# A change to a kernel

A Trainium2 kernel in Tile. Each change is traced through the code before it is run; then its result is given, and at the end why.

## The inputs

From the reference program:

~~~python
kernel_name = 'mk_conv_preact_d2_conv_nhwc128_61e03d'
~~~

The reference program's inputs, by name, type and shape:

~~~text
x: float32 [32, 56, 56, 128]
L0_conv_rpb_table: float32 [169, 4]
L0_conv_w_qkv: float32 [384, 128]
L0_conv_w_proj: float32 [128, 128]
L0_conv_b_proj: float32 [128]
L1_conv_w0: float32 [128, 128, 32]
L1_conv_w1: float32 [128, 128, 32]
L1_conv_W1: float32 [128, 512]
L1_conv_b1: float32 [512]
L1_conv_W2: float32 [512, 128]
L1_conv_b2: float32 [128]
~~~

## The kernel

This version passes the check below. Parts that the changes do not touch are left out, as marked.

~~~python
from contextlib import ExitStack
import numpy as np
import concourse.bass as bass
import concourse.tile as tile
from concourse import mybir
from concourse.masks import make_identity
from concourse._compat import with_exitstack
F32 = mybir.dt.float32
AF = mybir.ActivationFunctionType
ALU = mybir.AluOpType
AX = mybir.AxisListType
P = 128
S = 56
C = 128
WS = 7
SS = 3
SE = S + SS
NH = 4
HD = C // NH
WT = WS * WS
NWR = S // WS
RT = WS * S
NT = S * S
NM = 32
FF = 512
NF = FF // P
TC = 2 * S
NCH = NT // TC
NG = NT // (8 * S)
GT = 8 * S
NL = 4 * S
JP = 64
HB = 512
HALVES = (slice(0, P // 2), slice(P // 2, P))
SQRT_S = float(np.sqrt(float(S)))
QS = HD ** (-0.5)
FF_GROUPS = (HB, HB, HB, HB, HB, 320, 256)
FF_AT = (8, 9, 10, 12, 13, 14, 15)
KB = 32
CONV_BEGIN = NWR + 3
# ... lines 41 to 61 left out
):
    nc = tc.nc
    NB = x.shape[0]
    const = ctx.enter_context(tc.tile_pool(name="const", bufs=1))
    big = ctx.enter_context(tc.tile_pool(name="big", bufs=1))
    work = ctx.enter_context(tc.tile_pool(name="work", bufs=2))
    small = ctx.enter_context(tc.tile_pool(name="small", bufs=2))
    psum = ctx.enter_context(tc.tile_pool(name="psum", bufs=2, space=bass.MemoryType.PSUM))
    dram = ctx.enter_context(tc.tile_pool(name="dram", bufs=2, space=bass.MemoryType.DRAM))
    def bank(tag, bufs):
        return psum.tile([P, HB], F32, tag=tag, name=tag, bufs=bufs)
    def attn_bank():
        return bank("pa", 4)
    def conv_bank():
        return bank("pc", 4)
    def chunks_of(t, b, n0, n1):
        tok = t[b].rearrange("h w c -> (h w) c")
        wrap = (S - SS) // 2
        if n0 < wrap:
            e = min(n1, wrap)
            part = tok[SS * S + n0 * TC : SS * S + e * TC].rearrange("(n p) c -> p n c", p=TC)
            yield n0, e, slice(0, TC), part
        if n0 <= wrap < n1:
            yield wrap, wrap + 1, slice(0, S), t[b, S - 1].unsqueeze(1)
            yield wrap, wrap + 1, slice(S, TC), t[b, 0].unsqueeze(1)
        if n1 > wrap + 1:
            a = max(n0, wrap + 1)
            t0 = (2 * a + SS) % S * S
            part = tok[t0 : t0 + (n1 - a) * TC].rearrange("(n p) c -> p n c", p=TC)
            yield a, n1, slice(0, TC), part
    def halved(dst, lhsT, rhs, start=True, stop=True):
        for p in range(0, dst.shape[0], P // 2):
            ps = slice(p, min(p + P // 2, dst.shape[0]))
            nc.tensor.matmul(dst[ps], lhsT=lhsT[:, ps], rhs=rhs, start=start, stop=stop)
    def load_part(t, b, k):
        h = NCH // 2
        for a, e, p, src in chunks_of(x, b, k * h, (k + 1) * h):
            nc.sync.dma_start(t[p, a:e], src)
    def load_image(b, parts=2):
        t = big.tile([TC, NCH, C], F32, tag="xl", name="xl", bufs=2)
        for k in range(parts):
            load_part(t, b, k)
        return t
    xls = {0: load_image(0)}
    FIRST = ("gavg", "wqkv", "bproj")
    def const_load(shape, src, name):
        t = const.tile(shape, F32, tag=name, name=name)
        (nc.scalar if name in FIRST else nc.sync).dma_start(t, src)
        return t
    ident = const.tile([P, P], F32, tag="ident", name="ident")
    make_identity(nc, ident)
    ident_x = const.tile([TC, 2, SE], F32, tag="ident_x", name="ident_x")
    for r in range(2):
        nc.vector.tensor_copy(ident_x[:, r, :S], ident[:TC, r * S : (r + 1) * S])
        nc.vector.tensor_copy(ident_x[:, r, S:], ident[:TC, r * S : r * S + SS])
    gavg = const_load([P, P], group_avg, "gavg")
    wqkv = const_load([P, 3 * C], w_qkv_t, "wqkv")
    wproj = const_load([P, C], w_proj_t, "wproj")
    bproj = const_load([TC, C], b_proj.partition_broadcast(TC), "bproj")
    rpb = work.tile([P, 4, C], F32, tag="zT", name="rpb").rearrange("p n c -> p (n c)")
    rpb = rpb[:, : NH * WT].rearrange("p (h y x) -> p h y x", h=NH, y=WS)
    nc.vector.memset(rpb, 0.0)
    span = 2 * WS - 1
    with nc.allow_non_contiguous_dma(reason="relative position bias, once"):
        cols = work.tile([P, 4, C], F32, tag="zT", name="rpb_cols").rearrange("p n c -> p (n c)")
        cols = cols[:WS, : NH * span * WS].rearrange("p (h y x) -> p h y x", h=NH, y=span)
        for ix in range(WS):
            src = bass.AP(
                rpb_rev.tensor, rpb_rev.offset + WS - 1 - ix, [[span, NH * span], [1, WS]]
            )
            (nc.scalar if ix % 2 else nc.sync).dma_start(
# ... lines 133 to 139 left out
    mask_sb = work.tile([P, 4, C], F32, tag="res", name="mask").rearrange("p n c -> p (n c)")
# ... lines 141 to 143 left out
        rows = slice(hh * JP, hh * JP + WT)
        for k, src in enumerate((shift_mask[:, 0, 0:WT], shift_mask[:, 2, JP : JP + WT])):
            nc.sync.dma_start(mask_sb[rows, :, k], src.rearrange("r p j -> p r j"))
    NP = NWR // 2
    bm = const.tile([P, 2, 2, NP, 2, WT], F32, tag="bm", name="bm")
    nc.gpsimd.memset(bm, 0.0)
    rpb_f = rpb.rearrange("p (t u) y x -> p t u (y x)", u=2)
    def bias_and_mask(engine, r, t, half):
        rows = slice(half * JP, half * JP + WT)
        for k, p0, p1 in ((0, 0, NP - half), (1, NP - half, NP)):
            for p in range(p0, p1):
                engine.tensor_tensor(
                    bm[rows, r, t, p],
                    rpb_f[rows, t],
                    mask_sb[rows, r, k].unsqueeze(1).to_broadcast([WT, 2, WT]),
                    ALU.add,
                )
    for t in range(2):
        for half in range(2):
            bias_and_mask(nc.vector, 0, t, half)
    dct_w = const_load([TC, 2 * NM], dct, "dct_w")
    dct_h = const.tile([TC, 2 * NM], F32, tag="dct_h", name="dct_h")
# ... lines 166 to 168 left out
    idctw = const.tile([P, 2 * S], F32, tag="idctw", name="idctw")
    idcth = const.tile([P, S, 2], F32, tag="idcth", name="idcth")
    def back_weights(li):
        if li == 0:
            nc.gpsimd.memset(idctw, 0.0)
            nc.gpsimd.memset(idcth, 0.0)
        with nc.allow_non_contiguous_dma(reason="constant, once"):
            for blk in range(4 * li, 4 * li + 4):
                ls = slice(blk * NM // 2, (blk + 1) * NM // 2)
                modes = slice(blk // 2 * NM + blk % 2, (blk // 2 + 1) * NM, 2)
                nc.sync.dma_start(idctw[ls], idct_w[modes, li * 2 * S : (li + 1) * 2 * S])
                src = idct_h.rearrange("p (h r) -> p h r", r=4)[modes, :, 2 * li : 2 * li + 2]
                nc.sync.dma_start(idcth[ls, : S - SS], src[:, SS:])
                nc.sync.dma_start(idcth[ls, S - SS :], src[:, :SS])
    w1sb = const.tile([P, NM, C], F32, tag="w1sb", name="w1sb")
    w0sb = const.tile([P, NM, C], F32, tag="w0sb", name="w0sb")
    def mix_weights(k):
        dst, src = ((w1sb, w1), (w0sb, w0))[k // 4]
        m = slice(k % 4 * NM // 4, (k % 4 + 1) * NM // 4)
        nc.gpsimd.memset(dst[:, m.start, :1], 0.0)
        nc.sync.dma_start(dst[:, m], src[:, m])
    wff1 = const.tile([P, FF], F32, tag="wff1", name="wff1")
    b1sb = const.tile([P, NF], F32, tag="b1sb", name="b1sb")
    wff2 = const.tile([P, NF, C], F32, tag="wff2", name="wff2")
    b2sb = const.tile([P, C], F32, tag="b2sb", name="b2sb")
    def ff_weights():
        nc.sync.dma_start(wff1, W1)
        nc.sync.dma_start(b1sb, b1.rearrange("(f p) -> p f", p=P))
        nc.sync.dma_start(wff2, W2.rearrange("(f p) o -> p f o", p=P))
        nc.sync.dma_start(b2sb, b2.partition_broadcast(P))
    mhalf = const.tile([P, 1], F32, tag="mhalf", name="mhalf")
    nc.gpsimd.memset(mhalf, -0.5)
    gmean = const.tile([TC, P], F32, tag="gmean", name="gmean")
    nc.gpsimd.memset(gmean, 1.0 / (4 * NT))
    k_sb = big.tile([P, 2, NWR, WT], F32, tag="k", name="k")
    heads = const.tile([P, 2], F32, tag="heads", name="heads")
    nc.vector.memset(heads, 0.0)
    for h in range(NH):
        nc.vector.memset(heads[h * HD : (h + 1) * HD, h % 2 : h % 2 + 1], 1.0)
    q_sb = big.tile([P, RT + JP - WT], F32, tag="q", name="q")
    nc.gpsimd.memset(q_sb, 0.0)
    v_sb = [big.tile([P, NP, C], F32, tag=f"v{i}", name=f"v{i}") for i in range(3)]
    a_sb = [big.tile([P, NH, NP, WT], F32, tag=f"a{i}", name=f"a{i}") for i in range(2)]
    own_sb = big.tile([P, 2, NH * NP, KB], F32, tag="own_blocks", name="own_blocks")
    off_sb = big.tile([P, 2, NH * NP, KB], F32, tag="off_blocks", name="off_blocks")
    nc.gpsimd.memset(own_sb, 0.0)
    nc.gpsimd.memset(off_sb, 0.0)
    class Image:
        pass
    def image_begin(b):
        im = Image()
        im.b = b
        im.half = b not in xls
        im.x = load_image(b, 1) if im.half else xls.pop(b)
        im.xw, im.eT = {}, {}
        im.st = small.tile([P, NWR, 6], F32, tag="st0", name="st0", bufs=2)
        im.part = small.tile([TC, 2, C // 4, NWR], F32, tag="part", name="part", bufs=1)
        im.scr = dram.tile([S, S, C], F32, tag="scr", name="scr", bufs=2)
        return im
    def image_groups(im, i):
        pt = [conv_bank() if i % 4 else attn_bank() for _ in range(2)]
        pts = [
            p[:, : n * S].rearrange("p (j r s) -> p j r s", r=n, s=WS) for p, n in zip(pt, (8, 6))
        ]
        for c in range(7):
            nc.tensor.transpose(
                pts[c // 4][:, :, 2 * (c % 4) : 2 * (c % 4) + 2],
                im.x[:, WS * i // 2 + c],
                ident_x[:, :, SS:].rearrange("p r (j s) -> p j r s", s=WS),
            )
        for k in range(2):
            im.xw[i + k] = big.tile([P, RT + JP - WT], F32, tag="xw", name="xw", bufs=10)
            nc.gpsimd.memset(im.xw[i + k][:, RT:], 0.0)
            xw = im.xw[i + k][:, :RT]
            dst = xw.rearrange("p (j r s) -> p j r s", r=WS, s=WS)
            if k:
                nc.scalar.copy(dst[:, :, 0], pts[0][:, :, WS])
                nc.scalar.copy(
                    dst[:, :, 1:].rearrange("p j r s -> p j (r s)"),
                    pts[1].rearrange("p j r s -> p j (r s)"),
                )
            else:
                nc.scalar.copy(
                    dst.rearrange("p j r s -> p j (r s)"),
                    pts[0][:, :, :WS].rearrange("p j r s -> p j (r s)"),
                )
            nc.vector.bn_stats(im.st[:, i + k], xw)
        if im.b > 1:
            image_bias(im, i)
    def image_bias(im, i):
        n0, n1 = WS * i // 2, WS * (i + 2) // 2
        for a, e in ((n0, n0 + 4), (n0 + 4, n1)):
            piece = im.x[:, a:e]
            nc.gpsimd.tensor_tensor(
                piece, piece, bproj.unsqueeze(1).to_broadcast([TC, e - a, C]), ALU.add
            )
    stat = const.tile([P, C // 4], F32, tag="stat", name="stat")
    nc.vector.memset(stat, 0.0)
    def image_norm(im):
        GR = C // 16
        def average(out, src):
            sums = small.tile([P, GR], F32, tag="gsums", name="gsums", bufs=2)
            nc.vector.tensor_reduce(
                sums, src.rearrange("p (g c) -> p g c", c=4), axis=AX.X, op=ALU.add
            )
            nc.vector.tensor_scalar(
                out.rearrange("p (g c) -> p g c", c=4),
                sums.unsqueeze(2).to_broadcast([P, GR, 4]),
                0.25,
                None,
                ALU.mult,
            )
        yield
        nc.vector.bn_aggr(stat[:, 0:2], im.st)
        turned = small.tile([P, 32], F32, tag="turned", name="turned", bufs=2)
        nc.vector.transpose(turned, stat)
        mean = small.tile([P, 2, 32], F32, tag="gmeans", name="gmeans", bufs=2)
        average(mean[:, 0], turned)
        nc.vector.tensor_tensor(turned, turned, mean[:, 0], ALU.subtract)
        nc.vector.tensor_tensor(turned, turned, turned, ALU.mult)
        average(mean[:, 1], turned)
        back = small.tile([P, 2, 32], F32, tag="back", name="back", bufs=2)
        nc.vector.transpose(
            back.rearrange("p k c -> p (k c)"), mean.rearrange("p k c -> p (k c)")
        )
        gm = back[:, 0, 0:1]
        nc.vector.tensor_scalar(im.xw[0][:, RT : RT + 1], gm, -1.0, None, ALU.mult)
        ve = small.tile([P, 1], F32, tag="ve", name="ve")
        nc.vector.scalar_tensor_tensor(
            out=ve, in0=back[:, 0, 1:2], scalar=1e-5, in1=back[:, 1, 0:1], op0=ALU.add, op1=ALU.add
        )
        rstd = small.tile([P, 1], F32, tag="rstd0", name="rstd0")
        nc.gpsimd.tensor_tensor(rstd, ve, mhalf, ALU.pow)
        im.w = work.tile([P, 3 * C], F32, tag="wn", name="wn")
        im.bias = small.tile([P, 5], F32, tag="bqkv", name="bqkv")
        yield
        nb = small.tile([P, 1], F32, tag="nb0", name="nb0")
        nc.vector.scalar_tensor_tensor(
            out=nb, in0=gm, scalar=-1.0, in1=rstd, op0=ALU.mult, op1=ALU.mult
        )
        nc.scalar.mul(im.w, wqkv, rstd)
        yield
        pb = attn_bank()
        halved(pb[:, 0:1], wqkv[:, 2 * C :], nb)
        nc.vector.tensor_copy(im.bias[:, 2:3], pb[:, 0:1])
        yield
    def attn_qk(im, i, first):
        n = RT if i else RT + 1
        q, src = q_sb, im.xw[i][:, :n]
        pq = attn_bank()
        halved(pq[:, :n], im.w[:, 0:C], src)
        if i == 0:
            nc.scalar.mul(im.bias[:, 0:1], pq[:, RT:n], QS)
        nc.scalar.activation(
            q[:, :RT], pq[:, :RT], AF.Identity, bias=im.bias[:, 0:1], scale=QS
        )
        pk = attn_bank()
        halved(pk[:, :n], im.w[:, C : 2 * C], src)
        if i == 0:
            for u in range(2):
                nc.scalar.mul(im.bias[:, 3 + u : 4 + u], pk[:, RT:n], heads[:, u : u + 1])
        pk3 = pk[:, :RT].rearrange("p (w j) -> p w j", j=WT)
        nc.scalar.activation(
            k_sb[:, 0], pk3, AF.Identity, bias=im.bias[:, 3:4], scale=heads[:, 0:1]
        )
        if first:
            nc.scalar.activation(
                k_sb[:, 1], pk3, AF.Identity, bias=im.bias[:, 4:5], scale=heads[:, 1:2]
            )
        else:
            nc.vector.tensor_scalar(
                k_sb[:, 1], pk3, heads[:, 1:2], im.bias[:, 4:5], ALU.mult, ALU.add
            )
    def attn_v(im, i, r):
        pv = attn_bank()
        for w in range(NWR):
            hs = HALVES[w % 2]
            j = w // 2
            nc.tensor.matmul(
                pv[hs, j * C : (j + 1) * C],
                lhsT=im.xw[i][:, w * WT : w * WT + JP],
                rhs=im.w[:, 2 * C : 3 * C],
                start=True,
                stop=True,
            )
        nc.scalar.copy(v_sb[r % 3].rearrange("j p c -> j (p c)"), pv)
    def attn_scores(im, i, r):
        q, a = q_sb, a_sb[r % 2]
        ps = [attn_bank(), attn_bank()]
        for pr in range(NP):
            for hp in range(2):
                cs = HALVES[hp]
                for e in range(2):
                    w = 2 * pr + e
                    nc.tensor.matmul(
                        ps[hp][HALVES[e], pr * 2 * WT : (pr + 1) * 2 * WT],
                        lhsT=q[cs, w * WT : w * WT + JP],
# ... lines 366 to 376 left out
    def attn_max(r):
        a3 = a_sb[r % 2].rearrange("p t w j -> p (t w) j")
        mx = small.tile([P, 2 * NWR], F32, tag="mx", name="mx")
        nc.vector.tensor_reduce(mx, a3, axis=AX.X, op=ALU.max)
        nc.gpsimd.tensor_tensor(
            a3, a3, mx.unsqueeze(2).to_broadcast([P, 2 * NWR, WT]), ALU.subtract
        )
    def attn_exp(r):
        a2 = a_sb[r % 2].rearrange("p t w j -> p (t w j)")
        nc.scalar.activation(a2, a2, AF.Exp)
    def attn_divide(r, turn):
        a3 = a_sb[r % 2].rearrange("p t w j -> p (t w) j")
        sm = small.tile([P, 2 * NWR], F32, tag="sm", name="sm")
        nc.vector.tensor_reduce(sm, a3, axis=AX.X, op=ALU.add)
        rs = small.tile([P, 2 * NWR], F32, tag="rs", name="rs")
        nc.vector.reciprocal(rs, sm)
        turn()
        for dst in (off_sb, own_sb):
            for k, (j0, n) in enumerate(((0, KB), (KB, WT - KB))):
                nc.gpsimd.tensor_tensor(
                    dst[:, k, :, :n],
                    a3[:, :, j0 : j0 + n],
                    rs.unsqueeze(2).to_broadcast([P, 2 * NWR, n]),
                    ALU.mult,
                )
        for p in range(0, P, JP):
            lo, hi = slice(p, p + KB), slice(p + KB, p + JP)
            nc.sync.dma_start(own_sb[lo, 1], off_sb[hi, 0])
            nc.sync.dma_start(own_sb[hi, 0], off_sb[lo, 1])
    def attn_transpose(im, i):
        eT = work.tile([P, NH * NP, JP], F32, tag="eT", name="eT")
        nc.vector.transpose(eT.rearrange("p t (k j) -> p k t j", k=2), own_sb)
        im.eT[i] = eT
    def attn_values(im, i, r):
        v = v_sb[r % 3]
        po = [attn_bank(), attn_bank()]
        HALF = RT // 2
        po4 = [p[:, :HALF].rearrange("p (r n s) -> p n r s", r=WS, s=WS) for p in po]
        eT = im.eT.pop(i)
        for pr in range(NP):
            for h in range(NH):
                for u in range(2):
                    ks = slice(u * JP, u * JP + WT)
                    nc.tensor.matmul(
                        po4[u][h * HD : (h + 1) * HD, pr],
                        lhsT=v[ks, pr, h * HD : (h + 1) * HD],
                        rhs=eT[ks, h * NP + pr, :WT],
                        start=True,
                        stop=True,
                    )
        if i % 2 == 0:
            im.oT = work.tile([P, 2 * RT], F32, tag="oT", name="oT")
        oT = im.oT
        oTr = oT[:, i % 2 * RT : (i % 2 + 1) * RT].rearrange("p (r x) -> p r x", x=S)
        for u in range(2):
            src = po[u][:, :HALF].rearrange("p (r f x) -> p r f x", r=WS, f=NP)
            n = NP - u
            dst = bass.AP(
                oTr.tensor,
                oTr[:, :, SS + u * WS :].offset,
                [oTr.ap[0], [S, WS], [2 * WS, n], [1, WS]],
            )
            parts = [(dst, src[:, :, :n])]
            if u:
                parts += [
                    (oTr[:, :, S - WS + SS :], src[:, :, n, : WS - SS]),
                    (oTr[:, :, 0:SS], src[:, :, n, WS - SS :]),
                ]
            for d, f in parts:
                if u:
                    nc.vector.tensor_scalar(d, f, im.bias[:, 2:3], None, ALU.add)
                else:
                    nc.scalar.activation(d, f, AF.Identity, bias=im.bias[:, 2:3])
    def attn_project(im, i):
        oT = im.oT
        n0, n1 = WS * i // 2, WS * (i + 1) // 2
        base = i // 2 * WS
        pp = attn_bank()
        for n in range(n0, n1):
            halved(
                pp[:TC, (n - n0) * C : (n - n0 + 1) * C],
                oT[:, (n - base) * TC : (n - base + 1) * TC],
                wproj,
            )
        piece = im.x[:, n0:n1]
        nc.vector.tensor_tensor(
            piece,
            pp[:TC, : (n1 - n0) * C].rearrange("p (n c) -> p n c", c=C),
            piece,
            ALU.add,
        )
        nc.sync.dma_start(
            im.scr[2 * n0 : 2 * n1].rearrange("(n r) w c -> (r w) n c", r=2), piece
        )
    def attn_sums(im, i):
        n0, n1 = WS * i // 2, WS * (i + 1) // 2
        piece = im.x[:, n0:n1]
        nc.vector.tensor_reduce(
            im.part[:, 0, :, i],
            piece.rearrange("p n (g c) -> p g n c", c=4),
            axis=AX.XY,
            op=ALU.add,
        )
        yield
        sq = work.tile([P, 4, C], F32, tag="z", name="sq", bufs=3)[:TC, : n1 - n0]
        nc.scalar.activation(sq, piece, AF.Square)
        nc.vector.tensor_reduce(
            im.part[:, 1, :, i],
            sq.rearrange("p n (g c) -> p g n c", c=4),
            axis=AX.XY,
            op=ALU.add,
        )
        yield
    def fourier_stats(im):
        tot = small.tile([TC, 2, C // 4], F32, tag="tot", name="tot")
        nc.vector.tensor_reduce(
            tot.rearrange("p k g -> p (k g)"),
            im.part.rearrange("p k g i -> p (k g) i")[:, :, : NWR - 1],
            axis=AX.X,
            op=ALU.add,
        )
        yield
        pg = attn_bank()
        rows = (tot, im.part[:, :, :, NWR - 1])
        for k, t in enumerate(rows):
            t = t.rearrange("p k g -> p (k g)")
            halved(pg[:, : C // 2], gmean, t, start=(k == 0), stop=(k == 1))
        own = small.tile([P, 2, C // 4], F32, tag="own", name="own", bufs=1)
        nc.vector.scalar_tensor_tensor(
            out=own,
            in0=pg[:, : C // 2].rearrange("p (k g) -> p k g", k=2),
            scalar=4.0,
            in1=gavg.rearrange("p (g c) -> p g c", c=4)[:, :, 0]
            .unsqueeze(1)
            .to_broadcast([P, 2, C // 4]),
            op0=ALU.mult,
            op1=ALU.mult,
        )
        ms = small.tile([P, 2], F32, tag="ms", name="ms")
        nc.vector.tensor_reduce(ms, own, axis=AX.X, op=ALU.add)
        nm2 = small.tile([P, 1], F32, tag="nm2", name="nm2")
        nc.vector.scalar_tensor_tensor(
            out=nm2, in0=ms[:, 0:1], scalar=-1.0, in1=ms[:, 0:1], op0=ALU.mult, op1=ALU.mult
        )
        ve = small.tile([P, 1], F32, tag="ve1", name="ve1")
        nc.vector.scalar_tensor_tensor(
            out=ve, in0=nm2, scalar=1e-5, in1=ms[:, 1:2], op0=ALU.add, op1=ALU.add
        )
        rstd = small.tile([P, 1], F32, tag="rstd1", name="rstd1")
        nc.gpsimd.tensor_tensor(rstd, ve, mhalf, ALU.pow)
        shift = small.tile([P, 1], F32, tag="shift", name="shift")
        nc.vector.scalar_tensor_tensor(
            out=shift, in0=ms[:, 0:1], scalar=-SQRT_S, in1=rstd, op0=ALU.mult, op1=ALU.mult
        )
        im.rstd, im.shift = rstd, shift
        im.zT, im.zscr = {}, {}
        yield
    CH = 7
    def transform(im, width, g):
        if g == 0:
            y = big.tile([P, NM * S + JP - S], F32, tag="y", name="y", bufs=2)
            nc.gpsimd.memset(y[:, NM * S :], 0.0)
            if width:
                im.yw = y
            else:
                im.yh = y
        y = im.yw if width else im.yh
        if width:
            tok = im.x[:, CH * g : CH * (g + 1)]
        else:
            tok = im.cols.pop(g)
        dct_sb = dct_w if width else dct_h
        py = conv_bank()
        for c in range(CH):
            for hs in HALVES:
                nc.tensor.matmul(
                    py[hs, c * 2 * NM : (c + 1) * 2 * NM],
                    lhsT=tok[:, c, hs],
                    rhs=dct_sb,
                    start=True,
                    stop=True,
                )
        y = y[:, : NM * S].rearrange("p (k s) -> p k s", s=S)
        nc.scalar.mul(
            y[:, :, 2 * CH * g : 2 * CH * (g + 1)].rearrange("p k (n r) -> p k n r", r=2),
            py[:, : 2 * CH * NM].rearrange("p (n k r) -> p k n r", k=NM, r=2),
            im.rstd,
        )
        if g == NCH // CH - 1:
            nc.scalar.activation(y[:, 0], y[:, 0], AF.Identity, bias=im.shift)
    def load_columns(im, g):
        t = work.tile([TC, CH, C], F32, tag="htok", name="htok", bufs=2)
        src = im.scr.rearrange("h (n r) c -> r h n c", r=2)
        for r in range(2):
            nc.sync.dma_start(t[r * S : (r + 1) * S], src[r, :, CH * g : CH * (g + 1)])
        im.cols[g] = t
    def mix(im, width, g):
        y, wmix = (im.yw, w0sb) if width else (im.yh, w1sb)
        if g == 0:
            im.zscr[width] = dram.tile([S, 2, NM // 2, C], F32, tag="zscr", name="zscr", bufs=3)
# ... lines 577 to 587 left out
        z = work.tile([P, 4, C], F32, tag="z", name="z", bufs=3)
# ... lines 589 to 593 left out
    LINES = [(l, min(16, S - l)) for l in range(0, S, 16)]
    def load_modes(im, width, g):
        l0, n = LINES[g]
        zT = work.tile([P, 4, C], F32, tag="zT", name="zT", bufs=2)
        nc.sync.dma_start(
            zT[:, : n // 4],
            im.zscr[width][l0 : l0 + n].rearrange("(m r) u k c -> (r u k) m c", r=4),
        )
        im.zT[width, g] = zT
    def modes_back(im, width, g):
        if not width and g == 0:
            im.xf = big.tile([P, S, S], F32, tag="xf", name="xf", bufs=2)
# ... lines 606 to 630 left out
    def ff_in(im, g):
        t0, n = sum(FF_GROUPS[:g]), FF_GROUPS[g]
        k, last = n // P, n % P
        xff = im.xf.rearrange("p r w -> p (r w)")
        scr_tok = im.scr.rearrange("h w c -> (h w) c")
        res = work.tile([P, 4, C], F32, tag="res", name="res")
        nc.sync.dma_start(
            res[:, :k], scr_tok[t0 : t0 + k * P].rearrange("(n p) c -> p n c", p=P)
        )
        if last:
            nc.sync.dma_start(res[:last, k], scr_tok[t0 + k * P : t0 + n])
        for c0, c1, m in ((0, k, P), (k, k + 1, last)):
            if m:
                nc.gpsimd.tensor_tensor(
                    res[:m, c0:c1],
                    res[:m, c0:c1],
                    b2sb[:m].unsqueeze(1).to_broadcast([m, c1 - c0, C]),
                    ALU.add,
                )
        im.res = res
        im.hid = []
        for f in range(NF):
            ph = conv_bank()
            halved(ph[:, :n], wff1[:, f * P : (f + 1) * P], xff[:, t0 : t0 + n])
            hf = work.tile([P, HB], F32, tag="hid", name="hid", bufs=NF)
            nc.scalar.activation(hf[:, :n], ph[:, :n], AF.Relu, bias=b1sb[:, f : f + 1])
            im.hid.append(hf)
    def ff_out(im, g):
        t0, n = sum(FF_GROUPS[:g]), FF_GROUPS[g]
        k, last = n // P, n % P
# ... lines 661 to 673 left out
        parts = [(0, k, P), (k, k + 1, last)]
# ... lines 675 to 701 left out
    images = {}
    def row(r):
        return (images[r // NWR], r % NWR) if 0 <= r < NB * NWR else (None, 0)
    def fourier(cycle):
        b, c = divmod(cycle - CONV_BEGIN, NWR)
        return [(images[b - k], c + k * NWR) for k in (1, 0) if 0 <= b - k < NB]
    def back_groups(c):
        if c in (5, 6, 7, 8):
            return [(c >= 7, (c + 1) % 2 * 2 + j) for j in range(2)]
        return []
    def load_back(cycle):
        for im, c in fourier(cycle):
            for width, g in back_groups(c):
                load_modes(im, width, g)
    def nothing():
        while True:
            yield
    def start_stats(im):
        im.stats = fourier_stats(im)
        im.cols = {}
        next(im.stats)
    def load_first(cycle):
        for im, c in fourier(cycle):
            if c == 0:
                load_columns(im, 0)
                load_columns(im, 1)
    def divide_and_turn(cycle):
        def turn():
            im, i = row(cycle - 2)
            if im:
                attn_transpose(im, i)
        if row(cycle - 1)[0]:
            attn_divide(cycle - 1, turn)
        else:
            turn()
    def halves_first(cycle, norm):
        begins = [im for im, c in fourier(cycle) if c == 0]
        for im in begins:
            if cycle > CONV_BEGIN:
                start_stats(im)
        last, j = row(cycle - 4)
        sums = attn_sums(last, j) if last and cycle > CONV_BEGIN else nothing()
        if not begins:
            divide_and_turn(cycle)
        next(sums)
        im, i = row(cycle)
        if begins:
            next(sums)
            divide_and_turn(cycle)
        if im:
            attn_qk(im, i, False)
        if has_ff(cycle):
            next(norm, None)
        if not begins:
            next(sums)
        for im, c in fourier(cycle):
            if c in FF_AT:
                ff_in(im, FF_AT.index(c))
    def has_ff(cycle):
        return any(c in FF_AT for _, c in fourier(cycle))
    def half_columns(cycle, rest=False):
        for im, c in fourier(cycle):
            if rest and c != 3:
                continue
            if c == 0:
                next(im.stats)
                for g in range(4):
                    transform(im, True, g)
            elif c in (1, 2):
                for g in (2 * c - 2, 2 * c - 1):
                    transform(im, False, g)
                    if c == 1:
                        load_columns(im, g + 2)
            elif c == 3:
                for g in range(2):
                    mix(im, False, g + 2 * rest)
            elif c in (4, 5):
                for g in (2 * c - 8, 2 * c - 7):
                    mix(im, True, g)
    def quarters(cycle):
        def back():
            for im, c in fourier(cycle):
                for width, g in back_groups(c):
                    modes_back(im, width, g)
        if not has_ff(cycle):
            back()
        im, i = row(cycle)
        if im:
            attn_scores(im, i, cycle)
        if has_ff(cycle):
            back()
    def eighths(cycle):
        im, i = row(cycle - 3)
        if im:
            attn_values(im, i, cycle - 3)
    def next_groups(cycle):
        b, i = divmod(cycle, NWR)
        if b + 1 < NB:
            for j in ({4: (0, 2), 5: (4, 6)} if b == 0 else {6: (0, 2, 4, 6)}).get(i, ()):
                image_groups(images[b + 1], j)
    def last_out(cycle):
        for im, c in fourier(cycle):
            if c in FF_AT:
                ff_out(im, FF_AT.index(c))
    def halves_last(cycle, norm):
        im, i = row(cycle)
        if im:
            attn_v(im, i, cycle)
        if has_ff(cycle):
            half_columns(cycle)
        half_columns(cycle, True)
        load_back(cycle + 1)
        next_begin(cycle)
        load_first(cycle)
        next(norm, None)
        if row(cycle)[0]:
            attn_exp(cycle)
        im, j = row(cycle - 3)
        if im:
            last_out(cycle)
            attn_project(im, j)
    def next_begin(cycle):
        b, i = divmod(cycle, NWR)
        if b + 1 < NB and i == 3:
            images[b + 1] = image_begin(b + 1)
        if b + 1 < NB and i == 4 and images[b + 1].half:
            load_part(images[b + 1].x, b + 1, 1)
    def first_rows(cycle, norm):
        im, i = row(cycle)
        if im:
            attn_qk(im, i, True)
        if cycle:
            attn_exp(cycle - 1)
        im3, i3 = row(cycle - 3)
        if im3:
            attn_values(im3, i3, cycle - 3)
        divide_and_turn(cycle)
        if im:
            attn_scores(im, i, cycle)
            attn_max(cycle)
        if im3:
            attn_project(im3, i3)
        next(norm, None)
        last, j = row(cycle - 4)
        if last:
            for _ in attn_sums(last, j):
                pass
        if im:
            attn_v(im, i, cycle)
        if cycle < NWR // 2:
            image_bias(im, 2 * cycle)
        elif cycle >= NWR - 2 and cycle < NWR + 2:
            image_bias(images[1], 2 * (cycle - NWR + 2))
        if cycle in (4, 5):
            for half in range(2):
                bias_and_mask(nc.gpsimd, 1, cycle - 4, half)
        next_begin(cycle)
        next_groups(cycle)
        if cycle == 0 and NB > 1:
            xls[1] = load_image(1)
        if 1 < cycle < 10:
            mix_weights(cycle - 2)
        if cycle in (6, 7):
            back_weights(cycle - 6)
        if cycle == 8:
            ff_weights()
        if cycle == CONV_BEGIN - 1:
            start_stats(im3)
            for _ in attn_sums(im3, i3):
                pass
            attn_exp(cycle)
    ET = mybir.EngineType
    with tc.manual_schedule(engines={ET.PE, ET.Activation, ET.DVE, ET.Pool}):
        images[0] = image_begin(0)
        for i in range(0, NWR, 2):
            image_groups(images[0], i)
        norm = image_norm(images[0])
        for _ in range(3):
            next(norm)
        for cycle in range(NB * NWR + CONV_BEGIN + FF_AT[-1] - NWR + 1):
            if cycle < CONV_BEGIN:
                first_rows(cycle, norm)
            else:
                halves_first(cycle, norm)
                if not row(cycle - 3)[0]:
                    half_columns(cycle)
                    half_columns(cycle, True)
                    load_first(cycle)
                    last_out(cycle)
                    quarters(cycle)
                    load_back(cycle + 1)
                    continue
                if not has_ff(cycle):
                    half_columns(cycle)
                eighths(cycle)
                quarters(cycle)
                if not has_ff(cycle):
                    next(norm, None)
                if row(cycle)[0]:
                    attn_max(cycle)
                next_groups(cycle)
                halves_last(cycle, norm)
            b, i = divmod(cycle, NWR)
            if i == (NWR - 2 if b else NWR - 3) and b + 1 < NB:
                norm = image_norm(images[b + 1])
                next(norm, None)
def _constants():
    inner, edge = np.zeros(WS, np.int64), (np.arange(WS) >= WS - SS).astype(np.int64)
    mask = np.zeros((2, 3, P, WT), np.float32)
    for r, rows in enumerate((inner, edge)):
        for s in range(3):
            for half in range(2):
                cols = edge if (s == 2 and half == 1) else inner
                region = (2 * rows[:, None] + cols[None, :]).reshape(-1)
                m = np.where(region[:, None] != region[None, :], -100.0, 0.0)
                mask[r, s, half * JP : half * JP + WT] = m
    gavg = np.kron(np.eye(C // 4), np.full((4, 4), 0.25)).astype(np.float32)
    n = np.arange(S)
    d = np.cos(np.pi * (n[None, :] + 0.5) * np.arange(NM)[:, None] / S) * np.sqrt(2.0 / S)
    d[0] = np.sqrt(1.0 / S)
    two, four = np.eye(2), np.eye(4)
    dct = np.einsum("rq,kw->rwkq", two, d).reshape(TC, 2 * NM)
    idct_w = np.einsum("rq,kw->rkqw", four, d).reshape(4 * NM, NL)
    idct_h = np.einsum("rq,kh->rkhq", four, d).reshape(4 * NM, NL)
    out = {"shift_mask": mask, "group_avg": gavg, "dct": dct}
    out |= {"idct_w": idct_w, "idct_h": idct_h}
    return {k: np.ascontiguousarray(v, dtype=np.float32) for k, v in out.items()}
def kernel(**inputs):
# ... lines 930 to 948 left out
    for name, a in given.items():
        a = np.ascontiguousarray(a)
        arrays[f"in_{name}_dram"] = a
        args.append(
            nc.dram_tensor(
# ... lines 954 to 956 left out
    args.append(nc.dram_tensor("out_0_dram", x.shape, F32, kind="ExternalOutput").ap())
# ... lines 958 to 962 left out
~~~

## The check

Each version is built for the chip and then run in the instruction-level simulator with its race detector on. The run must end, and the outputs must be finite and agree with the reference within bounds. A version can fail by a data race, a semaphore race, a deadlock, NaN or inf, wrong values, a read of memory that it has not written, or a refusal by the build. The simulator fills memory that was never written with NaN and refuses most reads of bytes that still belong to an earlier tile. Tile gives a tile its slot at its first write; tiles of one tag take their slots in the order in which the code first writes them, while other ready work may be reordered; a deadlock over slots is found when the kernel is built. The race detector takes semaphore waits and drains, with what follows from them, as order. Queue order serves between TensorE's matmuls and transposes, except in the row-tile case below; on another engine it does not order a compute instruction's write after an earlier compute instruction's read, whatever the distance. It also counts as data races, when nothing orders them, two engines on one PSUM bank and 32-partition quadrant, reads included; two matmuls from different row tiles of one tiling mode into one bank and quadrant; and two Pool instructions in which different Q7 cores both read or both write the same 16 partitions, the cores being counted from each operand's start partition. A wait on an engine's compute instruction covers its earlier compute instructions. Most reads of SBUF or PSUM bytes last written under another tensor's name are refused, padding included.

## Change 1, to the kernel above

~~~diff
--- before.py
+++ after.py
@@ -3,7 +3,6 @@
 import concourse.bass as bass
 import concourse.tile as tile
 from concourse import mybir
-from concourse.masks import make_identity
 from concourse._compat import with_exitstack
 F32 = mybir.dt.float32
 AF = mybir.ActivationFunctionType
@@ -14,7 +13,6 @@
 C = 128
 WS = 7
 SS = 3
-SE = S + SS
 NH = 4
 HD = C // NH
 WT = WS * WS
@@ -93,27 +91,41 @@
         for p in range(0, dst.shape[0], P // 2):
             ps = slice(p, min(p + P // 2, dst.shape[0]))
             nc.tensor.matmul(dst[ps], lhsT=lhsT[:, ps], rhs=rhs, start=start, stop=stop)
-    def load_part(t, b, k):
-        h = NCH // 2
-        for a, e, p, src in chunks_of(x, b, k * h, (k + 1) * h):
-            nc.sync.dma_start(t[p, a:e], src)
-    def load_image(b, parts=2):
-        t = big.tile([TC, NCH, C], F32, tag="xl", name="xl", bufs=2)
-        for k in range(parts):
-            load_part(t, b, k)
+    def load_tokens(im, i):
+        n0, n1 = WS * i // 2, WS * (i + 1) // 2
+        t = work.tile([TC, 4, C], F32, tag="xr", name="xr", bufs=2)
+        for a, e, p, src in chunks_of(x, im.b, n0, n1):
+            nc.sync.dma_start(t[p, a - n0 : e - n0], src)
+        im.xr[i] = t
+    def add_bias(im, i):
+        n = WS * (i + 1) // 2 - WS * i // 2
+        piece = im.xr[i][:, :n]
+        nc.gpsimd.tensor_tensor(
+            piece, piece, bproj.unsqueeze(1).to_broadcast([TC, n, C]), ALU.add
+        )
+    HW = S // 2
+    def load_columns_of(dst, b, k, w0, w1, both=False):
+        rows = slice(k * (S - KB), k * (S - KB) + KB)
+        for cb in range(C // KB):
+            cs = slice(cb * KB, (cb + 1) * KB)
+            (nc.scalar if both and cb % 2 else nc.sync).dma_start(dst[cs], x[b, rows, w0:w1, cs])
+    def load_quarter(b, k, u):
+        t = work.tile([P, HW, KB], F32, tag="xin", name="xin", bufs=1)
+        load_columns_of(t, b, k, u * HW, (u + 1) * HW)
         return t
-    xls = {0: load_image(0)}
+    xins = {}
+    for k in range(2):
+        first = big.tile([P, NM * S + JP - S], F32, tag="y", name="xin_first", bufs=2)
+        first = first[:, : S * KB].rearrange("p (w c) -> p w c", w=S)
+        load_columns_of(first, 0, k, 0, S, True)
+        for u in range(2):
+            xins[0, k, u] = first[:, u * HW : (u + 1) * HW]
+    x1 = big.tile([TC, NCH, C], F32, tag="x1", name="x1")
     FIRST = ("gavg", "wqkv", "bproj")
     def const_load(shape, src, name):
         t = const.tile(shape, F32, tag=name, name=name)
         (nc.scalar if name in FIRST else nc.sync).dma_start(t, src)
         return t
-    ident = const.tile([P, P], F32, tag="ident", name="ident")
-    make_identity(nc, ident)
-    ident_x = const.tile([TC, 2, SE], F32, tag="ident_x", name="ident_x")
-    for r in range(2):
-        nc.vector.tensor_copy(ident_x[:, r, :S], ident[:TC, r * S : (r + 1) * S])
-        nc.vector.tensor_copy(ident_x[:, r, S:], ident[:TC, r * S : r * S + SS])
     gavg = const_load([P, P], group_avg, "gavg")
     wqkv = const_load([P, 3 * C], w_qkv_t, "wqkv")
     wproj = const_load([P, C], w_proj_t, "wproj")
@@ -218,50 +230,42 @@
     def image_begin(b):
         im = Image()
         im.b = b
-        im.half = b not in xls
-        im.x = load_image(b, 1) if im.half else xls.pop(b)
-        im.xw, im.eT = {}, {}
+        im.half, im.xw, im.xr, im.eT = {}, {}, {}, {}
         im.st = small.tile([P, NWR, 6], F32, tag="st0", name="st0", bufs=2)
         im.part = small.tile([TC, 2, C // 4, NWR], F32, tag="part", name="part", bufs=1)
         im.scr = dram.tile([S, S, C], F32, tag="scr", name="scr", bufs=2)
         return im
-    def image_groups(im, i):
-        pt = [conv_bank() if i % 4 else attn_bank() for _ in range(2)]
-        pts = [
-            p[:, : n * S].rearrange("p (j r s) -> p j r s", r=n, s=WS) for p, n in zip(pt, (8, 6))
-        ]
-        for c in range(7):
-            nc.tensor.transpose(
-                pts[c // 4][:, :, 2 * (c % 4) : 2 * (c % 4) + 2],
-                im.x[:, WS * i // 2 + c],
-                ident_x[:, :, SS:].rearrange("p r (j s) -> p j r s", s=WS),
-            )
-        for k in range(2):
-            im.xw[i + k] = big.tile([P, RT + JP - WT], F32, tag="xw", name="xw", bufs=10)
-            nc.gpsimd.memset(im.xw[i + k][:, RT:], 0.0)
-            xw = im.xw[i + k][:, :RT]
-            dst = xw.rearrange("p (j r s) -> p j r s", r=WS, s=WS)
+    ROWS = (KB, KB + SS)
+    def turn_quarter(im, k, u):
+        slot = WS * ROWS[k]
+        if u == 0:
+            im.half[k] = big.tile(
+                [P, NWR * WS * ROWS[1] + JP - WT], F32, tag="xw", name="xw", bufs=3
+            )
+            nc.gpsimd.memset(im.half[k][:, NWR * slot : NWR * slot + JP - WT], 0.0)
+        slots = im.half[k][:, : NWR * slot].rearrange("p (j h s) -> p s j h", j=NWR, s=WS)
+        slots = slots[:, :, :, :KB]
+        xin = xins.pop((im.b, k, u)).rearrange("p (m s) c -> p s m c", s=WS)
+        m0, m1 = u * NP, (u + 1) * NP
+        nc.vector.transpose(slots[:, : WS - SS, m0:m1], xin[:, SS:])
+        if u == 0:
+            nc.vector.transpose(slots[:, WS - SS :, NWR - 1], xin[:, :SS, 0])
+            nc.vector.transpose(slots[:, WS - SS :, : NP - 1], xin[:, :SS, 1:])
+        else:
+            nc.vector.transpose(slots[:, WS - SS :, m0 - 1 : m1 - 1], xin[:, :SS])
             if k:
-                nc.scalar.copy(dst[:, :, 0], pts[0][:, :, WS])
-                nc.scalar.copy(
-                    dst[:, :, 1:].rearrange("p j r s -> p j (r s)"),
-                    pts[1].rearrange("p j r s -> p j (r s)"),
+                a, b = (
+                    t[:, : NWR * WS * n].rearrange("p (j h s) -> p j h s", j=NWR, s=WS)
+                    for t, n in zip((im.half[0], im.half[1]), ROWS)
                 )
-            else:
-                nc.scalar.copy(
-                    dst.rearrange("p j r s -> p j (r s)"),
-                    pts[0][:, :, :WS].rearrange("p j r s -> p j (r s)"),
-                )
-            nc.vector.bn_stats(im.st[:, i + k], xw)
-        if im.b > 1:
-            image_bias(im, i)
-    def image_bias(im, i):
-        n0, n1 = WS * i // 2, WS * (i + 2) // 2
-        for a, e in ((n0, n0 + 4), (n0 + 4, n1)):
-            piece = im.x[:, a:e]
-            nc.gpsimd.tensor_tensor(
-                piece, piece, bproj.unsqueeze(1).to_broadcast([TC, e - a, C]), ALU.add
-            )
+                nc.gpsimd.tensor_copy(b[:, :, KB:], a[:, :, :SS])
+        im.first = (SS * WS, WS * WS)
+        windows = im.half[k][:, : NWR * slot].rearrange("p (j t) -> p j t", j=NWR)
+        for i in range(NP):
+            t0 = im.first[k] + i * WT
+            im.xw[NP * k + i] = windows[:, :, t0 : t0 + WT]
+    def row_stats(im, i):
+        nc.vector.bn_stats(im.st[:, i], im.xw[i])
     stat = const.tile([P, C // 4], F32, tag="stat", name="stat")
     nc.vector.memset(stat, 0.0)
     def image_norm(im):
@@ -292,7 +296,8 @@
             back.rearrange("p k c -> p (k c)"), mean.rearrange("p k c -> p (k c)")
         )
         gm = back[:, 0, 0:1]
-        nc.vector.tensor_scalar(im.xw[0][:, RT : RT + 1], gm, -1.0, None, ALU.mult)
+        im.mean = small.tile([P, 1], F32, tag="mean0", name="mean0")
+        nc.vector.tensor_scalar(im.mean, gm, -1.0, None, ALU.mult)
         ve = small.tile([P, 1], F32, tag="ve", name="ve")
         nc.vector.scalar_tensor_tensor(
             out=ve, in0=back[:, 0, 1:2], scalar=1e-5, in1=back[:, 1, 0:1], op0=ALU.add, op1=ALU.add
@@ -312,41 +317,41 @@
         halved(pb[:, 0:1], wqkv[:, 2 * C :], nb)
         nc.vector.tensor_copy(im.bias[:, 2:3], pb[:, 0:1])
         yield
-    def attn_qk(im, i, first):
-        n = RT if i else RT + 1
-        q, src = q_sb, im.xw[i][:, :n]
-        pq = attn_bank()
-        halved(pq[:, :n], im.w[:, 0:C], src)
+    def attn_qk(im, i):
+        def product(part):
+            p = attn_bank()
+            w = im.w[:, part * C : (part + 1) * C]
+            halved(p[:, :RT].rearrange("p (j t) -> p j t", t=WT), w, im.xw[i])
+            if i == 0:
+                halved(p[:, RT : RT + 1], w, im.mean)
+            return p
+        pq = product(0)
         if i == 0:
-            nc.scalar.mul(im.bias[:, 0:1], pq[:, RT:n], QS)
+            nc.scalar.mul(im.bias[:, 0:1], pq[:, RT : RT + 1], QS)
         nc.scalar.activation(
-            q[:, :RT], pq[:, :RT], AF.Identity, bias=im.bias[:, 0:1], scale=QS
-        )
-        pk = attn_bank()
-        halved(pk[:, :n], im.w[:, C : 2 * C], src)
+            q_sb[:, :RT], pq[:, :RT], AF.Identity, bias=im.bias[:, 0:1], scale=QS
+        )
+        pk = product(1)
         if i == 0:
             for u in range(2):
-                nc.scalar.mul(im.bias[:, 3 + u : 4 + u], pk[:, RT:n], heads[:, u : u + 1])
-        pk3 = pk[:, :RT].rearrange("p (w j) -> p w j", j=WT)
-        nc.scalar.activation(
-            k_sb[:, 0], pk3, AF.Identity, bias=im.bias[:, 3:4], scale=heads[:, 0:1]
-        )
-        if first:
+                nc.scalar.mul(
+                    im.bias[:, 3 + u : 4 + u], pk[:, RT : RT + 1], heads[:, u : u + 1]
+                )
+        for u in range(2):
             nc.scalar.activation(
-                k_sb[:, 1], pk3, AF.Identity, bias=im.bias[:, 4:5], scale=heads[:, 1:2]
-            )
-        else:
-            nc.vector.tensor_scalar(
-                k_sb[:, 1], pk3, heads[:, 1:2], im.bias[:, 4:5], ALU.mult, ALU.add
+                k_sb[:, u],
+                pk[:, :RT].rearrange("p (w j) -> p w j", j=WT),
+                AF.Identity,
+                bias=im.bias[:, 3 + u : 4 + u],
+                scale=heads[:, u : u + 1],
             )
     def attn_v(im, i, r):
         pv = attn_bank()
         for w in range(NWR):
-            hs = HALVES[w % 2]
-            j = w // 2
+            t0 = w * WS * ROWS[i // NP] + im.first[i // NP] + i % NP * WT
             nc.tensor.matmul(
-                pv[hs, j * C : (j + 1) * C],
-                lhsT=im.xw[i][:, w * WT : w * WT + JP],
+                pv[HALVES[w % 2], w // 2 * C : (w // 2 + 1) * C],
+                lhsT=im.half[i // NP][:, t0 : t0 + JP],
                 rhs=im.w[:, 2 * C : 3 * C],
                 start=True,
                 stop=True,
@@ -458,11 +463,11 @@
                 oT[:, (n - base) * TC : (n - base + 1) * TC],
                 wproj,
             )
-        piece = im.x[:, n0:n1]
+        piece = x1[:, n0:n1]
         nc.vector.tensor_tensor(
             piece,
             pp[:TC, : (n1 - n0) * C].rearrange("p (n c) -> p n c", c=C),
-            piece,
+            im.xr.pop(i)[:, : n1 - n0],
             ALU.add,
         )
         nc.sync.dma_start(
@@ -470,14 +475,13 @@
         )
     def attn_sums(im, i):
         n0, n1 = WS * i // 2, WS * (i + 1) // 2
-        piece = im.x[:, n0:n1]
+        piece = x1[:, n0:n1]
         nc.vector.tensor_reduce(
             im.part[:, 0, :, i],
             piece.rearrange("p n (g c) -> p g n c", c=4),
             axis=AX.XY,
             op=ALU.add,
         )
-        yield
         sq = work.tile([P, 4, C], F32, tag="z", name="sq", bufs=3)[:TC, : n1 - n0]
         nc.scalar.activation(sq, piece, AF.Square)
         nc.vector.tensor_reduce(
@@ -486,7 +490,6 @@
             axis=AX.XY,
             op=ALU.add,
         )
-        yield
     def fourier_stats(im):
         tot = small.tile([TC, 2, C // 4], F32, tag="tot", name="tot")
         nc.vector.tensor_reduce(
@@ -542,7 +545,7 @@
                 im.yh = y
         y = im.yw if width else im.yh
         if width:
-            tok = im.x[:, CH * g : CH * (g + 1)]
+            tok = x1[:, CH * g : CH * (g + 1)]
         else:
             tok = im.cols.pop(g)
         dct_sb = dct_w if width else dct_h
@@ -713,9 +716,6 @@
         for im, c in fourier(cycle):
             for width, g in back_groups(c):
                 load_modes(im, width, g)
-    def nothing():
-        while True:
-            yield
     def start_stats(im):
         im.stats = fourier_stats(im)
         im.cols = {}
@@ -734,29 +734,30 @@
             attn_divide(cycle - 1, turn)
         else:
             turn()
+    def tokens(cycle):
+        im, i = row(cycle - 2)
+        if im:
+            load_tokens(im, i)
+            add_bias(im, i)
     def halves_first(cycle, norm):
         begins = [im for im, c in fourier(cycle) if c == 0]
         for im in begins:
             if cycle > CONV_BEGIN:
                 start_stats(im)
         last, j = row(cycle - 4)
-        sums = attn_sums(last, j) if last and cycle > CONV_BEGIN else nothing()
-        if not begins:
-            divide_and_turn(cycle)
-        next(sums)
+        if last and cycle > CONV_BEGIN:
+            attn_sums(last, j)
+        divide_and_turn(cycle)
         im, i = row(cycle)
-        if begins:
-            next(sums)
-            divide_and_turn(cycle)
         if im:
-            attn_qk(im, i, False)
+            attn_qk(im, i)
         if has_ff(cycle):
             next(norm, None)
-        if not begins:
-            next(sums)
         for im, c in fourier(cycle):
             if c in FF_AT:
                 ff_in(im, FF_AT.index(c))
+        for im in begins:
+            next(im.stats)
     def has_ff(cycle):
         return any(c in FF_AT for _, c in fourier(cycle))
     def half_columns(cycle, rest=False):
@@ -764,7 +765,6 @@
             if rest and c != 3:
                 continue
             if c == 0:
-                next(im.stats)
                 for g in range(4):
                     transform(im, True, g)
             elif c in (1, 2):
@@ -796,9 +796,11 @@
             attn_values(im, i, cycle - 3)
     def next_groups(cycle):
         b, i = divmod(cycle, NWR)
-        if b + 1 < NB:
-            for j in ({4: (0, 2), 5: (4, 6)} if b == 0 else {6: (0, 2, 4, 6)}).get(i, ()):
-                image_groups(images[b + 1], j)
+        if b + 1 < NB and NP - 1 <= i < 2 * NP - 1:
+            im, k = images[b + 1], i - NP + 1
+            turn_quarter(im, k // 2, k % 2)
+            for j in ((), (0, 1), (2, 3), (4, 5, 6, 7))[k]:
+                row_stats(im, j)
     def last_out(cycle):
         for im, c in fourier(cycle):
             if c in FF_AT:
@@ -822,14 +824,15 @@
             attn_project(im, j)
     def next_begin(cycle):
         b, i = divmod(cycle, NWR)
-        if b + 1 < NB and i == 3:
-            images[b + 1] = image_begin(b + 1)
-        if b + 1 < NB and i == 4 and images[b + 1].half:
-            load_part(images[b + 1].x, b + 1, 1)
+        if b + 1 < NB and NP - 2 <= i < 2 * NP - 2:
+            k = i - NP + 2
+            if k == 0:
+                images[b + 1] = image_begin(b + 1)
+            xins[b + 1, k // 2, k % 2] = load_quarter(b + 1, k // 2, k % 2)
     def first_rows(cycle, norm):
         im, i = row(cycle)
         if im:
-            attn_qk(im, i, True)
+            attn_qk(im, i)
         if cycle:
             attn_exp(cycle - 1)
         im3, i3 = row(cycle - 3)
@@ -844,21 +847,15 @@
         next(norm, None)
         last, j = row(cycle - 4)
         if last:
-            for _ in attn_sums(last, j):
-                pass
+            attn_sums(last, j)
         if im:
             attn_v(im, i, cycle)
-        if cycle < NWR // 2:
-            image_bias(im, 2 * cycle)
-        elif cycle >= NWR - 2 and cycle < NWR + 2:
-            image_bias(images[1], 2 * (cycle - NWR + 2))
+        tokens(cycle)
         if cycle in (4, 5):
             for half in range(2):
                 bias_and_mask(nc.gpsimd, 1, cycle - 4, half)
         next_begin(cycle)
         next_groups(cycle)
-        if cycle == 0 and NB > 1:
-            xls[1] = load_image(1)
         if 1 < cycle < 10:
             mix_weights(cycle - 2)
         if cycle in (6, 7):
@@ -867,14 +864,16 @@
             ff_weights()
         if cycle == CONV_BEGIN - 1:
             start_stats(im3)
-            for _ in attn_sums(im3, i3):
-                pass
+            attn_sums(im3, i3)
             attn_exp(cycle)
     ET = mybir.EngineType
     with tc.manual_schedule(engines={ET.PE, ET.Activation, ET.DVE, ET.Pool}):
         images[0] = image_begin(0)
-        for i in range(0, NWR, 2):
-            image_groups(images[0], i)
+        for k in range(2):
+            for u in range(2):
+                turn_quarter(images[0], k, u)
+            for i in range(NP * k, NP * k + NP):
+                row_stats(images[0], i)
         norm = image_norm(images[0])
         for _ in range(3):
             next(norm)
@@ -899,10 +898,11 @@
                     next(norm, None)
                 if row(cycle)[0]:
                     attn_max(cycle)
+                tokens(cycle)
                 next_groups(cycle)
                 halves_last(cycle, norm)
             b, i = divmod(cycle, NWR)
-            if i == (NWR - 2 if b else NWR - 3) and b + 1 < NB:
+            if i == NWR - 2 and b + 1 < NB:
                 norm = image_norm(images[b + 1])
                 next(norm, None)
 def _constants():
~~~

### Trace

1. The diff, hunk by hunk.
- Imports and `SE` removed; `make_identity`, `ident` and `ident_x` go with them.
- `load_part`/`load_image` (tag `xl`) replaced by `load_tokens` (tag `xr`, bufs 2), `add_bias`, `load_columns_of` and `load_quarter` (tag `xin`, bufs 1); `xin_first` uses tag `y`; one persistent `x1`.
- `image_groups`/`image_bias` replaced by `turn_quarter` (DVE transposes, tag `xw`, bufs 3) and `row_stats`.
- `image_norm`: the mean goes to the new tile `mean0`.
- `attn_qk`: two matmuls per bank when `i == 0`; `k_sb[:, 1]` always on ScalarE. `attn_v` takes its lhsT from `im.half`.
- `attn_project`, `attn_sums` and `transform` use `x1`; the yields of `attn_sums` go.
- Cycle functions: `nothing` goes, `tokens` is new, and `next_groups`, `next_begin`, `halves_first`, `half_columns` and `first_rows` are altered.
- Main loop: norm creation moves from `(NWR - 2 if b else NWR - 3)` to `NWR - 2`.

2. Space. Removed per partition: `xl` 2×14336, `xw` 10×1628, ident 512, ident_x 472, in all 45936 bytes. Added: `x1` 14336, `xw` 3×7900 = 23700, `xr` 4096, `xin` 3584, in all 45716 bytes plus a few for `mean0`. No growth that matters.

3. Input loads. `dst[cs]` is 32 partitions of [w, 32]; the source `x[b, rows, w0:w1, cs]` is [32 rows, w, 32 channels]. The rows are 0..31 for k=0 and 24..55 for k=1. All four channel blocks fill 128 partitions. `xin_first` has 1800 columns, of which 1792 are used and written, so its later reads are of written bytes.

4. Does `turn_quarter` put each pixel in the right place? Column w = 7m+s, rolled by 3. For s>=3 the slot is s-3 and j=m: `slots[:, : WS - SS, m0:m1]` matches `xin[:, SS:]`, both [P,4,4,32]. For s<3, j=m-1: u=0 sends m=0 to j=7 and m=1..3 to j=0..2; u=1 sends m=4..7 to j=3..6. For k=1 the wrapped rows 32..34 come from `a[:, :, :SS]`, [P,8,3,7] on both sides. Row 4 starts at original row 31, h=7, offset 49 = `WS * WS`; the last window ends at 49+4·49 = 245 = 35·7. Row 0 starts at h=3, offset 21. The layout closes. DVE transposes work in 32×32 blocks by the Trainium skill's VectorE page, and the channel blocks are 32 wide and start at multiples of 32.

5. `xw` slots. Image 0 takes two. Image 1 half 0 is first written in cycle 3 (third slot); half 1 in cycle 5 reuses image 0 half 0, last read by `attn_v` of row 3 in cycle 3. Image 2 half 0 in cycle 11 takes image 0 half 1, last read in cycle 7. No cycle of waits.

6. `xin` with bufs=1. In `first_rows`, `next_begin(3)` loads quarter 1 before `next_groups(3)` turns quarter 0. Does this lock? The second load waits for the slot, whose release waits for the transposes of quarter 0 on DVE. Those transposes need only the earlier load, and nothing before them needs the later load. The sync queue is not in `manual_schedule`, so other loads may pass. It closes.

7. `x1` is one buffer for all images. In cycle 11 image 0's `transform(im, True, g)` reads it, and `attn_project` of image 1 row 0 writes it, later in the code in each branch (`half_columns` before the end of `halves_last`). Row 7 sums are in `part` before `next(im.stats)` reads them. Tile orders the write after the reads.

8. `xr`: `tokens(cycle)` loads row cycle-2, and `attn_project` pops row cycle-3; at most two are live, as bufs allows.

9. `product`: the mean matmul writes column 392 of the bank with `start=True`. The Trainium skill's PSUM page says that this clears bits, not data, so columns 0..391 stay. `im.mean` is written in `image_norm`'s second stage. `bn_stats` now takes an [P,8,49] pattern; the Trainium skill does not say how the builder treats it, so this remains a small open risk.

10. Norm timing. When is `im.w` written, and when is it first read? Stages of `image_norm`: next 1 stops at the leading `yield`; next 2 runs `bn_aggr` and only names the tile, `im.w = work.tile(...)`; next 3 runs `nc.scalar.mul(im.w, wqkv, rstd)`; next 4 does `pb`. Image 0 gets `for _ in range(3): next(norm)` before cycle 0, so its weights exist.

11. Image 1 by hand. In the old code the generator starts at the end of cycle 5 (next 1), then `first_rows` gives one `next(norm, None)` in cycle 6 (next 2) and one in cycle 7 (next 3), so `im.w` is written before cycle 8. In the new code `if i == NWR - 2 and b + 1 < NB:` fires at the end of cycle 6 (next 1). Cycle 7 is below `CONV_BEGIN` = 11, so `first_rows` runs its single `next(norm, None)`: next 2. Cycle 8 then begins `first_rows` with `im, i = row(8)`, which is image 1 row 0, and `attn_qk(im, i)` at once. Its `w = im.w[:, part * C : ...]` is the matmul's lhsT. The write is next 3, which comes only later in cycle 8, after `attn_scores` and `attn_project`.

12. Might another call advance the generator in cycle 7? `halves_first` and `halves_last` hold the others, and they run only from cycle 11. Later images are safe: cycle 15 runs two nexts (one in `halves_first` or before `attn_max`, one in `halves_last`), giving stages 2 and 3. Only image 1 falls short. Does image 1 exist? The passing code evaluates `image_bias(images[1], ...)` unguarded in cycles 6 to 9, so NB is at least 2.

13. Consequence. Image 1's `im.w` is a new tile of tag `wn` (bufs 2), not image 0's. In cycle 8 the TensorE reads it with no earlier write under that name in traced order; TensorE order is fixed by `manual_schedule`, and Tile's dependence tracking makes the later `scalar.mul` wait behind the read, not the reverse. It is a read of memory never written for this tile, on every schedule.

14. Weighing. The transposes, slots, `x1` and `xr` close; `bn_stats` on a split pattern is only a possible doubt. The certain fault is the unwritten `im.w` in `attn_qk` at cycle 8, caused by moving the norm start one cycle later while `first_rows` still advances one stage per cycle. The forecast is a failure by a read of memory never written.

Verdict before the run: it reads memory that it has not written, or goes out of bounds (chance of passing: 4 in 100).

### Result

The version read memory that it had not written, or went out of bounds.

~~~text
RuntimeError: Attempt to read data for sbuf tensor wn_1040 (id: 110) accessed memory that's uninitialized
~~~

## Trying a fix

Steps 10 to 13 found this fault: `wn_1040` in the message is tile `wn`, image 1's `im.w`, read by `attn_qk` at cycle 8. A repair can supply one stage more for image 1 only, after cycle 6's `row_stats`; restoring `NWR - 3` would aggregate unwritten statistics.

~~~diff
--- before.py
+++ after.py
@@ -905,5 +905,6 @@
             if i == NWR - 2 and b + 1 < NB:
                 norm = image_norm(images[b + 1])
-                next(norm, None)
+                for _ in range(1 if b else 2):
+                    next(norm, None)
 def _constants():
     inner, edge = np.zeros(WS, np.int64), (np.arange(WS) >= WS - SS).astype(np.int64)
~~~

At the end of cycle 6 all eight `row_stats` of image 1 are issued, so stage 2 can aggregate there; cycle 7 then writes `im.w` before cycle 8 reads it. No tile or slot is added, and later images keep their counts. The remaining risk is code first reached after cycle 8: the shared `x1`, the reused `xw` and `xin` slots, and the values from `bn_stats` on a split pattern. Passing is likely. Chance of passing: 84 in 100.

The patched version passed the check.

The run confirms the two stages at the end of cycle 6; the patched version was not run on a chip. The patch cures the fault and gives up no part of the change. A second `next(norm, None)` in cycle 7 of `first_rows` is another place (not run). The forecast's "code first reached after cycle 8" is false of three of its four items: `bn_stats` runs before cycle 0, `xin` is reused from cycle 3 and `xw` from cycle 5. Only the reuse of `x1` by a second image, in cycle 11, comes after cycle 8.

## Why change 1 failed

The deciding rule comes from the code: a generator emits a stage only where `next` is called, so the third stage's write of `im.w` has to be traced before the first `attn_qk` of that image. The run that failed bears this out.

Before the change, `NWR - 3` started image 1's generator at the end of cycle 5, and stage 3 fell in cycle 7. A chip would be harmed too: image 1's first q and k would be made from whatever the slot held (not run).

The trace in hindsight. Steps 10 to 13 decided it, with the right cause and cycle count. Two statements are false. Step 1 counts "two matmuls per bank when `i == 0`", but `product` makes two `halved` calls there and each issues two matmuls, so the bank gets four; nothing rests on it. Step 12 says of the other `next` calls "`halves_first` and `halves_last` hold the others". The main loop's body holds one as well, under `if not has_ff(cycle):`, besides the call at the generator's creation, which step 11 counts, and the prologue's three for image 0. The call under `if not has_ff(cycle):` too runs only from cycle 11, so the finding stands, and step 12 itself counts it for cycle 15. The numbers of steps 2 to 5 recount correctly. The patched version keeps `bn_stats` on the [P, 8, 49] view, the single-slot `xin` and the shared `x1`, and passes, which settles the doubt of step 9 and the questions of steps 6 and 7 for the check, not for the chip.

To carry over. When a change moves the creation of a generator that emits instructions in stages, recount the `next` calls made before the first consumer, separately for each loop branch that advances it.
